# Index staging for the edge gathers moved from GpSimd to ScalarE, and the three-way bf16 split of the node features software-pipelined across ScalarE, VectorE and TensorE

A Trainium2 kernel in raw Bass, reviewed for correctness before it was run.

## The reference

~~~python
import numpy as np
import jax
import jax.numpy as jnp
def _softmax(x, axis=-1):
    return jax.nn.softmax(x, axis=axis)
def _gelu(x):
    return jax.nn.gelu(x, approximate=True)
def _silu(x):
    return jax.nn.silu(x)
def _sigmoid(x):
    return jax.nn.sigmoid(x)
def _layernorm(x, axis=-1, eps=1e-05):
    m = jnp.mean(x, axis=axis, keepdims=True)
    v = jnp.var(x, axis=axis, keepdims=True)
    return (x - m) / jnp.sqrt(v + eps)
def _scatter_add(tgt, idx, src, axis=0):
    return tgt.at[idx].add(src)
def _segment_sum(src, seg, n):
    return jax.ops.segment_sum(src, seg, n)
kernel_name = 'mk_gnn_resnorm_d2_gnn_r32_baa2d3'
def setup_inputs(seed: int=0):
    np.random.seed(seed)
    _w = jnp.asarray
    def _rec_inputs():
        import jax
        import jax.numpy as jnp
        _gk = jax.random.key(seed)
        x = -0.000202 + 1 * jax.random.normal(jax.random.fold_in(_gk, 1), (3125, 128), jnp.float32)
        src = jax.random.randint(jax.random.fold_in(_gk, 2), (100000,), 0, 3125, jnp.int32)
        dst = jax.random.randint(jax.random.fold_in(_gk, 3), (100000,), 0, 3125, jnp.int32)
        _o = jnp.argsort(dst, stable=True)
        src = src[_o]
        dst = dst[_o]
        edge_attr_16 = 0.000254156 + 0.999948 * jax.random.normal(jax.random.fold_in(_gk, 12), (100000, 16), jnp.float32)
        edge_attr_16_n2 = 0.000254156 + 0.999948 * jax.random.normal(jax.random.fold_in(_gk, 13), (100000, 16), jnp.float32)
        return (x, src, dst, edge_attr_16, edge_attr_16_n2)
    x, src, dst, edge_attr_16, edge_attr_16_n2 = _rec_inputs()
    def _L0_gnn_setup():
        import jax, jax.numpy as jnp
        import numpy as np
        N = 50000
        E = 25000
        D_IN = 128
        SH = 16
        EA = 16
        H = 8
        DQ = 64
        DK = 64
        DV = 128
        HID = 64
        def _conv_per_edge(x_src, edge_attr, edge_sh, Wang, Wlin, W1, b1, W2):
            rad = jax.nn.relu(edge_attr @ W1 + b1) @ W2
            g = edge_sh @ Wang.T
            return x_src * g @ Wlin * rad
        key = jax.random.key(seed)
        ks = jax.random.split(key, 20)
        g = lambda k, shape, fan: jax.random.normal(k, shape, jnp.float32) / np.sqrt(fan)
        return {'node_attr': jax.random.normal(ks[0], (N, D_IN), jnp.float32), 'edge_attr': jax.random.normal(ks[1], (E, EA), jnp.float32), 'edge_sh': jax.random.normal(ks[2], (E, SH), jnp.float32), 'Wq': g(ks[3], (D_IN, DQ), D_IN), 'Wang_k': g(ks[4], (D_IN, SH), SH), 'Wlin_k': g(ks[5], (D_IN, DK), D_IN), 'W1k': g(ks[6], (EA, HID), EA), 'b1k': jnp.zeros((HID,), jnp.float32), 'W2k': g(ks[7], (HID, DK), HID), 'Wang_v': g(ks[8], (D_IN, SH), SH), 'Wlin_v': g(ks[9], (D_IN, DV), D_IN), 'W1v': g(ks[10], (EA, HID), EA), 'b1v': jnp.zeros((HID,), jnp.float32), 'W2v': g(ks[11], (HID, DV), HID), 'Wdot': g(ks[12], (DQ // H, DK // H), DQ // H), 'Wout': g(ks[13], (DV, DV), DV), 'edge_index': jax.random.randint(ks[14], (2, E), 0, N, jnp.int64)}
    _L0_gnn_all = _L0_gnn_setup()
    _L0_gnn_in = {k: v for k, v in _L0_gnn_all.items() if k in ('Wq', 'Wang_k', 'Wlin_k', 'W1k', 'b1k', 'W2k', 'Wang_v', 'Wlin_v', 'W1v', 'b1v', 'W2v', 'Wdot', 'Wout')}
    del _L0_gnn_all
    def _L1_gnn_setup():
        import jax, jax.numpy as jnp
        import numpy as np
        N_NODES = 3125
        N_EDGES = 50000
        D = 128
        L = 3
        BN_EPS = 1e-05
        key = jax.random.key(seed)
        ks = jax.random.split(key, 8)
        x = jax.random.normal(ks[0], (N_NODES, D), dtype=jnp.float32)
        edge_src = jax.random.randint(ks[1], (N_EDGES,), 0, N_NODES, dtype=jnp.int32)
        edge_dst = jax.random.randint(ks[2], (N_EDGES,), 0, N_NODES, dtype=jnp.int32)
        scale = 1.0 / np.sqrt(D)
        W1 = jax.random.normal(ks[3], (L, D, D), dtype=jnp.float32) * scale
        b1 = jnp.zeros((L, D), dtype=jnp.float32)
        W2 = jax.random.normal(ks[4], (L, D, D), dtype=jnp.float32) * scale
        b2 = jnp.zeros((L, D), dtype=jnp.float32)
        gamma = jnp.ones((L, D), dtype=jnp.float32)
        beta = jnp.zeros((L, D), dtype=jnp.float32)
        return {'x': x, 'edge_src': edge_src, 'edge_dst': edge_dst, 'W1': W1, 'b1': b1, 'W2': W2, 'b2': b2, 'gamma': gamma, 'beta': beta}
    _L1_gnn_all = _L1_gnn_setup()
    _L1_gnn_in = {k: v for k, v in _L1_gnn_all.items() if k in ('W1', 'b1', 'W2', 'b2', 'gamma', 'beta')}
    del _L1_gnn_all
    return {'x': x, 'src': src, 'dst': dst, 'edge_attr_16': edge_attr_16, 'edge_attr_16_n2': edge_attr_16_n2, 'L0_gnn_Wq': _L0_gnn_in['Wq'], 'L0_gnn_Wang_k': _L0_gnn_in['Wang_k'], 'L0_gnn_Wlin_k': _L0_gnn_in['Wlin_k'], 'L0_gnn_W1k': _L0_gnn_in['W1k'], 'L0_gnn_b1k': _L0_gnn_in['b1k'], 'L0_gnn_W2k': _L0_gnn_in['W2k'], 'L0_gnn_Wang_v': _L0_gnn_in['Wang_v'], 'L0_gnn_Wlin_v': _L0_gnn_in['Wlin_v'], 'L0_gnn_W1v': _L0_gnn_in['W1v'], 'L0_gnn_b1v': _L0_gnn_in['b1v'], 'L0_gnn_W2v': _L0_gnn_in['W2v'], 'L0_gnn_Wdot': _L0_gnn_in['Wdot'], 'L0_gnn_Wout': _L0_gnn_in['Wout'], 'L1_gnn_W1': _L1_gnn_in['W1'], 'L1_gnn_b1': _L1_gnn_in['b1'], 'L1_gnn_W2': _L1_gnn_in['W2'], 'L1_gnn_b2': _L1_gnn_in['b2'], 'L1_gnn_gamma': _L1_gnn_in['gamma'], 'L1_gnn_beta': _L1_gnn_in['beta']}
def reference(x, src, dst, edge_attr_16, edge_attr_16_n2, L0_gnn_Wq, L0_gnn_Wang_k, L0_gnn_Wlin_k, L0_gnn_W1k, L0_gnn_b1k, L0_gnn_W2k, L0_gnn_Wang_v, L0_gnn_Wlin_v, L0_gnn_W1v, L0_gnn_b1v, L0_gnn_W2v, L0_gnn_Wdot, L0_gnn_Wout, L1_gnn_W1, L1_gnn_b1, L1_gnn_W2, L1_gnn_b2, L1_gnn_gamma, L1_gnn_beta):
    import jax
    import jax.numpy as jnp
    def _L0_gnn_ref(node_attr, edge_attr, edge_sh, Wq, Wang_k, Wlin_k, W1k, b1k, W2k, Wang_v, Wlin_v, W1v, b1v, W2v, Wdot, Wout, edge_index):
        import jax, jax.numpy as jnp
        import numpy as np
        N = 50000
        E = 25000
        D_IN = 128
        SH = 16
        EA = 16
        H = 8
        DQ = 64
        DK = 64
        DV = 128
        HID = 64
        def _conv_per_edge(x_src, edge_attr, edge_sh, Wang, Wlin, W1, b1, W2):
            rad = jax.nn.relu(edge_attr @ W1 + b1) @ W2
            g = edge_sh @ Wang.T
            return x_src * g @ Wlin * rad
        src, dst = (edge_index[0], edge_index[1])
        n = node_attr.shape[0]
        e = src.shape[0]
        q = (node_attr @ Wq).reshape(n, H, DQ // H)
        x_src = node_attr[src]
        k = _conv_per_edge(x_src, edge_attr, edge_sh, Wang_k, Wlin_k, W1k, b1k, W2k).reshape(e, H, DK // H)
        v = _conv_per_edge(x_src, edge_attr, edge_sh, Wang_v, Wlin_v, W1v, b1v, W2v).reshape(e, H, DV // H)
        alpha = jnp.einsum('ehq,qk,ehk->eh', q[dst], Wdot, k)
        amax = jax.ops.segment_max(alpha, dst, num_segments=n)
        ealpha = jnp.exp(alpha - amax[dst])
        denom = jax.ops.segment_sum(ealpha, dst, num_segments=n)
        attn = ealpha / denom[dst]
        out = jax.ops.segment_sum(attn[..., None] * v, dst, num_segments=n)
        return out.reshape(n, DV) @ Wout
    def _L1_gnn_ref(x, edge_src, edge_dst, W1, b1, W2, b2, gamma, beta):
        import jax, jax.numpy as jnp
        import numpy as np
        N_NODES = 3125
        N_EDGES = 50000
        D = 128
        L = 3
        BN_EPS = 1e-05
        n = x.shape[0]
        for i in range(W1.shape[0]):
            agg = jax.ops.segment_sum(x[edge_src], edge_dst, num_segments=n)
            h = x + agg
            h = jnp.maximum(h @ W1[i] + b1[i], 0.0) @ W2[i] + b2[i]
            h = jnp.maximum(h, 0.0)
            mean = jnp.mean(h, axis=0)
            var = jnp.mean(jnp.square(h - mean), axis=0)
            x = gamma[i] * (h - mean) * jax.lax.rsqrt(var + BN_EPS) + beta[i]
        return x
    edge_index = jnp.stack([src, dst])
    x = _layernorm(x + _L0_gnn_ref(x, edge_attr_16, edge_attr_16_n2, L0_gnn_Wq, L0_gnn_Wang_k, L0_gnn_Wlin_k, L0_gnn_W1k, L0_gnn_b1k, L0_gnn_W2k, L0_gnn_Wang_v, L0_gnn_Wlin_v, L0_gnn_W1v, L0_gnn_b1v, L0_gnn_W2v, L0_gnn_Wdot, L0_gnn_Wout, edge_index), axis=-1)
    x = _layernorm(x + _L1_gnn_ref(x, src, dst, L1_gnn_W1, L1_gnn_b1, L1_gnn_W2, L1_gnn_b2, L1_gnn_gamma, L1_gnn_beta), axis=-1)
    return x
_drawn_inputs = setup_inputs
def setup_inputs(seed=0):
    import zlib
    import numpy as np
    out = dict(_drawn_inputs(seed))
    spreads = {'L0_gnn_b1k': (0.0, 0.1),
     'L0_gnn_b1v': (0.0, 0.1),
     'L1_gnn_b1': (0.0, 0.1),
     'L1_gnn_b2': (0.0, 0.1),
     'L1_gnn_gamma': (1.0, 0.2),
     'L1_gnn_beta': (0.0, 0.1)}
    factors = {}
    for name, (base, spread) in spreads.items():
        noise = np.random.default_rng([zlib.crc32(name.encode()), seed]).standard_normal(out[name].shape)
        drawn = base * np.exp(spread * noise) if base else spread * noise
        out[name] = jnp.asarray(drawn.astype(out[name].dtype))
    for name, factor in factors.items():
        out[name] = (out[name] * factor).astype(out[name].dtype)
    return out
~~~

## The kernel before

This version passed the check below.

Parts that the change does not touch are left out, as marked.

~~~python
from contextlib import ExitStack
import concourse.bass as bass
from concourse import mybir
F32 = mybir.dt.float32
F16 = mybir.dt.float16
I32 = mybir.dt.int32
BF16 = mybir.dt.bfloat16
ALU = mybir.AluOpType
ACT = mybir.ActivationFunctionType
AX_X = mybir.AxisListType.X
def gnn(nc, x, src, dst, edge_attr, edge_sh, Wq, Wang_k, Wlin_k, W1k, b1k, W2k, Wang_v, Wlin_v, W1v, b1v, W2v,
        Wdot, Wout, L_W1, L_b1, L_W2, L_b2, L_gamma, L_beta, out):
    N, D = x.shape
    E = src.shape[0]
    A = edge_attr.shape[1]
    HID = W1k.shape[1]
    DK = W2k.shape[1]
    HD = Wdot.shape[0]
    H = DK // HD
    DVH = D // H
    L = L_W1.shape[0]
    P = 125
    NB = N // P
    T = E // P
    G = 4
    GE = G * P
    IT = E // (2 * GE)
    CH = 10
    CE = E // CH
    CT = T // CH
    CG = (E // GE) // CH
    CHH = CH * H
    NC = E // GE
    SK = 4
    WA = 20
    NWA = -(-N // WA)
    RA = NC + NWA - 1
    SA = 2 * NC
    QA = SA // SK
    RB = NC + NB - 1
    SB = -(-RB // 16) * 16
    QB = SB // SK
    PW = NB * WA
    GW = 500 // WA
    TERMS = 6
    W_PART = (0, 1, 2, 0, 1, 0)
    PW_T = P + 1
    NV = 8
    BIG = -1.0e30
    W = D + H
    NG = [(g, min(4, NB - g)) for g in range(0, NB, 4)]
    assert N == NB * P and E == IT * 2 * GE and RA <= SA and QA <= 128 and E == CH * CE and GW * WA == 4 * P
    ctx = ExitStack()
    with ctx:
        def sb(name, shape, dt=F32):
            return ctx.enter_context(nc.sbuf_tensor(name, shape, dt))
        def sem(name):
            return ctx.enter_context(nc.semaphore(name))
        def dram(name, shape, dt=F32):
            return nc.dram_tensor(name, shape, dt, kind="Internal").ap()
# ... lines 61 to 63 left out
        DUMMY = 4
# ... lines 65 to 163 left out
        bank = [ctx.enter_context(nc.psum_tensor(f"bank{i}", [128, 512], F32)) for i in range(8)]
# ... lines 165 to 182 left out
        s_qT, s_qTc, s_qn, s_qnc, s_qst = sem("s_qT"), sem("s_qTc"), sem("s_qn"), sem("s_qnc"), sem("s_qst")
        s_idx = [sem(f"s_idx{q}") for q in range(2)]
        s_es = [sem(f"s_es{q}") for q in range(2)]
        s_gx = [sem(f"s_gx{q}") for q in range(2)]
        s_gq = [sem(f"s_gq{q}") for q in range(2)]
        s_vst = [sem(f"s_vst{q}") for q in range(2)]
        s_T, s_gk, s_gv, s_hid, s_E = sem("s_T"), sem("s_gk"), sem("s_gv"), sem("s_hid"), sem("s_E")
        s_sTc, s_xTc, s_hidc, s_radc = sem("s_sTc"), sem("s_xTc"), sem("s_hidc"), sem("s_radc")
        s_x1, s_xr, s_x2, s_x3 = sem("s_x1"), sem("s_xr"), sem("s_x2"), sem("s_x3")
        s_identb, s_wparts, s_wst = sem("s_identb"), sem("s_wparts"), sem("s_wst")
        s_y, s_v, s_t1, s_t2, s_al, s_vfree = (sem("s_y"), sem("s_v"), sem("s_t1"), sem("s_t2"), sem("s_al"),
                                               sem("s_vfree"))
        s_cnt0 = sem("s_cnt0")
        s_afree, s_st = sem("s_afree"), sem("s_st")
        s_pad, s_relaid = sem("s_pad"), sem("s_relaid")
        s_halo, s_dsts, s_alT, s_alc = sem("s_halo"), sem("s_dsts"), sem("s_alT"), sem("s_alc")
        s_endsd, s_endT, s_carT, s_rowE = sem("s_endsd"), sem("s_endT"), sem("s_carT"), sem("s_rowE")
        s_sub, s_exp, s_eT, s_eTc = sem("s_sub"), sem("s_exp"), sem("s_eT"), sem("s_eTc")
        s_vld = [sem(f"s_vld{u}") for u in range(NV)]
        s_cp = sem("s_cp")
        s_oh, s_sc, s_mm, s_acc, s_ready = sem("s_oh"), sem("s_sc"), sem("s_mm"), sem("s_acc"), sem("s_ready")
        s_deg0, s_deg, s_degT, s_flag, s_flagT = sem("s_deg0"), sem("s_deg"), sem("s_degT"), sem("s_flag"), sem("s_flagT")
        s_keepr, s_keepT, s_goal = sem("s_keepr"), sem("s_keepT"), sem("s_goal")
        s_ohA, s_bm, s_cnt, s_cbf, s_cres = sem("s_ohA"), sem("s_bm"), sem("s_cnt"), sem("s_cbf"), sem("s_cres")
        s_adst = [sem(f"s_adst{k}") for k in range(2)]
        s_arst = [sem(f"s_arst{k}") for k in range(2)]
        s_ald = [sem(f"s_ald{k}") for k in range(2)]
        s_main, s_ares, s_agg, s_hT = sem("s_main"), sem("s_ares"), sem("s_agg"), sem("s_hT")
        s_hi, s_r1, s_mid, s_parts, s_xfT = sem("s_hi"), sem("s_r1"), sem("s_mid"), sem("s_parts"), sem("s_xfT")
        s_nm, s_nfT, s_nfc = sem("s_nm"), sem("s_nfT"), sem("s_nfc")
        s_m1, s_m1c, s_m2, s_m2c = sem("s_m1"), sem("s_m1c"), sem("s_m2"), sem("s_m2c")
        s_var, s_sd, s_bn, s_bkT, s_bk, s_xst = (sem("s_var"), sem("s_sd"), sem("s_bn"), sem("s_bkT"), sem("s_bk"),
                                                 sem("s_xst"))
        s_out = sem("s_out")
        def done(g):
            return g + 3
        def one_ago(g):
            return g + 2
        def two_ago(g):
            return g + 1
        def within(g):
            return not isinstance(g, int) or g < NC
        def pair_bank(b):
            return bank[5 + 2 * b][0:P, :].rearrange("p (j c) -> p j c", j=2)
        NA = [(d * GW, min(GW, NWA - d * GW)) for d in range(-(-NWA // GW))]
        NGRP = len(NG)
        v_c = v_table.rearrange("(c p j) f -> c p (j f)", p=P, j=G)
        assert len(NA) == NGRP
        LG = [(l, d) for l in range(L) for d in range(NGRP)]
        block = ctx.enter_context(nc.Block())
        @block.sync
        def _(sp):
            with nc.allow_non_contiguous_dma(reason="one value for each chunk"):
                sp.dma_start(first_dst[:, :], dst.rearrange("(o c e) -> o c e", o=1, e=GE)[:, :, 0]).then_inc(s_fd, 16)
            sp.wait_ge(s_deg0, 1)
            sp.dma_start(deg0.bitcast(I32), dst.rearrange("(p e) -> p e", p=100)).then_inc(s_deg, 16)
            sp.dma_start(deg1.bitcast(I32)[0:99, :], dst[256:256 + 99000].rearrange("(p e) -> p e", p=99)).then_inc(s_deg, 16)
            sp.dma_start(deg1.bitcast(I32)[99:100, 0:E - 99256], dst[99256:E].rearrange("(p e) -> p e", p=1)).then_inc(s_deg, 16)
            sp.dma_start(x_nm[:, :, :], x.rearrange("(b p) f -> p b f", p=P)).then_inc(s_x, 16)
            sp.wait_ge(s_zero, 1)
            loads = [(Wq_sb[:, :], Wq), (Wlk[:, :], Wlin_k), (Wlv[:, :], Wlin_v),
# ... lines 244 to 251 left out
            with nc.allow_non_contiguous_dma(reason="two numbers for each step"):
                for k, q in enumerate((QA, QB)):
                    for w, tab in enumerate((c_i[k], w_i[k])):
                        sp.dma_start(walk_dram[k, w, 0:SK * q].rearrange("(k q) -> q k", k=SK), tab[:, :]).then_inc(s_walkst, 16)
# ... lines 256 to 277 left out
            def load_idx(i, q):
                at = bass.ds((2 * i + q) * G, G)
                sp.dma_start(idx_src[:, at], one(src_v, i)[0, q]).then_inc(s_idx[q], 16)
                sp.dma_start(idx_dst[:, at], one(dst_v, i)[0, q]).then_inc(s_idx[q], 16)
            def load_es(i, q):
                sp.dma_start(es[:, q, :, 0, :], one(ea_v, i)[0, q]).then_inc(s_es[q], 16)
# ... lines 284 to 296 left out
            for q in range(2):
                sp.wait_ge(s_idx[q], 32)
                load_idx(1, q)
                sp.wait_ge(s_xr, q + 1)
                load_es(1, q)
            def refill(i):
                for q in range(2):
                    if within(2 * i + q + 4):
                        sp.wait_ge(s_idx[q], 32 * i + 64)
                        sp.sem_inc(s_pad, 1)
                        load_idx(i + 2, q)
# ... lines 308 to 316 left out
            sp.wait_ge(s_halo, 1)
            sp.wait_ge(s_al, 2 * IT + 2)
            dview = bufR[0:CHH, :].bitcast(I32)
            for c in range(CH):
# ... lines 321 to 326 left out
            with sp.Fori(0, SB // NV) as i:
                for u in range(0, NV, 2):
                    c = sp.value_load(walkB[0:1, 0, bass.ds(NV * i + u, 1)], min_val=0, max_val=NC - 1)
                    sp.wait_ge(s_sc, NV * i + u + 1)
                    sp.sem_inc(s_pad, 1)
                    sp.dma_start(v_ring[:, u, :], v_c[bass.ds(c, 1)][0]).then_inc(s_vld[u], 16)
            def residue(n):
                w0, nw = NA[n % NGRP]
# ... lines 335 to 338 left out
            for n, (l, d) in enumerate(LG):
# ... lines 340 to 344 left out
                else:
                    sp.wait_ge(s_ready, 1)
                sp.dma_start(adj_sb[n % 2][:, 0:nw, :], adj[w0:w0 + nw].rearrange("w p c -> p w c")).then_inc(s_ald[n % 2], 16)
                if n >= 1:
                    residue(n - 1)
            residue(len(LG) - 1)
            sp.wait_ge(s_ready, 2)
            sp.dma_start(out.rearrange("(b p) f -> p b f", p=P),
                         tmp2.rearrange("p (b f) -> p b f", b=NB)).then_inc(s_out, 16)
            sp.wait_ge(s_out, 16)
        @block.gpsimd
        def _(pool):
# ... lines 357 to 361 left out
            pool.iota(iota_pair_i[:, :], pattern=[[1, PW]], base=0, channel_multiplier=0).then_inc(s_iota, 1)
            for k, q in enumerate((QA, QB)):
                pool.iota(step_i[k][:, :], pattern=[[q, SK]], base=0, channel_multiplier=1).then_inc(s_iota, 1)
            pool.iota(chunk_i[:, :], pattern=[[1, NC]], base=0, channel_multiplier=0).then_inc(s_iota, 1)
            pool.iota(dummy_i[:, :], pattern=[[0, SA // DUMMY], [1, DUMMY]], base=NWA, channel_multiplier=0).then_inc(s_iota, 1)
            pool.wait_ge(s_steps, 1)
            for rws, table, ci in ((srcR, src, c_i[0]), (dstR, dst, c_i[0]), (dstRB, dst, c_i[1])):
                for k in range(SK):
                    pool.indirect_dma_start(rws[:, k, :].bitcast(I32), None, table.rearrange("(c e) -> c e", e=GE),
                                            bass.IndirectOffsetOnAxis(ap=ci[:, k:k + 1], axis=0)).then_inc(s_rows, 16)
            pool.wait_ge(s_qst, 16)
            def gather_x(i, q, g):
                pool.wait_ge(s_idx[q], 32 * i + 32)
                pool.wait_ge(s_T, two_ago(g))
                pool.tensor_copy(idx_slot[:, q, 0:G], idx_src[:, bass.ds(g * G, G)]).then_inc(s_cp, 1)
                pool.wait_ge(s_cp, g + 1 if isinstance(g, int) and g < 2 else 2 * g - 1)
                pool.sem_inc(s_pad, 1)
                for j in range(G):
                    pool.indirect_dma_start(xg[:, q * G + j, :], None, x,
                                            bass.IndirectOffsetOnAxis(ap=idx_slot[:, q, j:j + 1], axis=0)).then_inc(s_gx[q], 16)
            def gather_q(i, q, g):
                pool.wait_ge(s_al, two_ago(g))
                pool.tensor_copy(idx_slot[:, q, G:2 * G], idx_dst[:, bass.ds(g * G, G)]).then_inc(s_cp, 1)
                pool.wait_ge(s_cp, 2 * g + 4 if within(g + 2) else g + NC + 1)
                pool.sem_inc(s_pad, 1)
                for j in range(G):
                    pool.indirect_dma_start(qg[:, q * G + j, :], None, q_table,
                                            bass.IndirectOffsetOnAxis(ap=idx_slot[:, q, G + j:G + j + 1], axis=0)).then_inc(s_gq[q], 16)
            gather_x(0, 0, 0)
            gather_x(0, 1, 1)
            with pool.Fori(0, IT - 1) as i:
                for q in range(2):
                    gather_x(i + 1, q, 2 * i + q + 2)
                    gather_q(i, q, 2 * i + q)
            for q in range(2):
                gather_q(IT - 1, q, NC - 2 + q)
            pool.sem_inc(s_sc, NV)
            pool.wait_ge(s_eTc, CG // 2 + CG)
            with pool.Fori(0, SB // NV) as i:
                cs = [pool.value_load(walkB[0:1, 0, bass.ds(NV * i + u, 1)], min_val=0, max_val=NC - 1) for u in range(NV)]
                for u in range(NV):
                    pool.wait_ge(s_mm, NV * i + u + 1)
                    pool.wait_ge(s_vld[u], 16 * i + 16)
                    e = alpha_em[:, bass.ds(cs[u] * (G * H), G * H)].rearrange("p (j h) -> p j h", j=G)
                    pool.tensor_copy(gs[:, u % 4, :, D:W], e)
                    pool.tensor_tensor(gs[:, u % 4, :, 0:D].rearrange("p j (h v) -> p j h v", h=H),
# ... lines 408 to 410 left out
        def _(act):
            for s in (s_sTc, s_xTc, s_hidc, s_radc):
                act.sem_inc(s, 2)
            act.wait_ge(s_wangT, 1)
            act.copy(W_src[:, 1:3, :], bank[7][0:A, 0:2 * D].rearrange("p (w f) -> p w f", w=2)).then_inc(s_wang, 1)
            for k, (g, m) in enumerate(NG):
                act.wait_ge(s_xnT, k + 1)
                act.copy(fT[:, g * P:(g + m) * P], bank[k % 2][:, 0:m * P]).then_inc(s_xn, 1)
            for k, (g, m) in enumerate(NG):
                act.wait_ge(s_qT, k + 1)
                act.copy(h1T[0:DK, g * P:(g + m) * P], bank[2 + k % 2][0:DK, 0:m * P]).then_inc(s_qTc, 1)
            def copies(g, q):
                act.wait_ge(s_T, done(g))
                act.wait_ge(s_hid, two_ago(g))
                act.copy(sT[:, q, :, :].rearrange("p w (j e) -> p (w j) e", j=G), turned[:, :, 0:P]).then_inc(s_sTc, 1)
                act.wait_ge(s_y, two_ago(g))
                act.copy(xT[:, q, :], bank[0][:, 0:GE]).then_inc(s_xTc, 1)
            def part1(i, q, g):
                act.wait_ge(s_es[q], 32 * i + 32)
                act.wait_ge(s_T, two_ago(g))
                act.copy(es_parts[:, q, :, 0:3, :],
                         es[:, q, :, :, :].rearrange("p j w a -> p (j w) a").unsqueeze(2).to_broadcast([P, 2 * G, 3, A])).then_inc(s_x1, 1)
            def part2(q, g):
                act.wait_ge(s_xr, g + 1)
                act.copy(es_parts[:, q, :, 3:5, :],
                         es_rest[:, q, :, :].unsqueeze(2).to_broadcast([P, 2 * G, 2, A])).then_inc(s_x2, 1)
            def relu(g, q):
                act.wait_ge(s_hid, done(g))
                act.wait_ge(s_E, two_ago(g))
                act.activation(hidT[:, q, :], bank[1][:, 0:GE], ACT.Relu, bias=b1c[:, 0:1]).then_inc(s_hidc, 1)
            def rads(g, q):
                act.wait_ge(s_E, done(g))
                act.wait_ge(s_al, two_ago(g))
                for b in range(2):
                    r = act.copy(rad[:, q, 2 * b:2 * b + 2, :], pair_bank(b)[:, :, 0:DK + D])
                r.then_inc(s_radc, 1)
            over = {}
            def put(n, k):
                w = act.value_load(goal[0:1, bass.ds(n, 1)], min_val=0, max_val=NWA + DUMMY - 1)
                act.wait_ge(s_cbf, n + 3)
                act.sem_inc(s_pad, 1)
                act.dma_start(adj[bass.ds(w, 1)][0], cnt_bf[:, k, :]).then_inc(s_adst[k], 16)
                with act.If(over["reg"]):
                    act.wait_ge(s_cres, n + 1)
                    act.sem_inc(s_pad, 1)
                    act.dma_start(adj_res[bass.ds(w, 1)][0], cnt_res[:, k, :]).then_inc(s_arst[k], 16)
                act.sem_inc(s_pad, 1)
            act.wait_ge(s_goal, 1)
            act.wait_ge(s_flag, 1)
            over["reg"] = act.value_load(flag_i[0:1, 0:1], min_val=0, max_val=1)
            act.sem_inc(s_cbf, 2)
            act.wait_ge(s_cnt0, 1)
            for k in range(2):
                act.dma_start(adj[NWA + 2 + k], cnt_bf[:, k, :]).then_inc(s_adst[k], 16)
                act.dma_start(adj_res[NWA + 2 + k], cnt_res[:, k, :]).then_inc(s_arst[k], 16)
            def slot(i, q):
                g = 2 * i + q
                first = isinstance(g, int) and g == 0
                if within(g + 3):
                    part1(i + 1 + q, 1 - q, g + 3)
                if within(g + 1):
                    relu(g + 1, 1 - q)
                if not first:
                    narrow_put(2 * g - 2, 0, g - 1)
                if within(g + 3):
                    part2(1 - q, g + 3)
                rads(g, q)
                if within(g + 2):
                    copies(g + 2, q)
                if not first:
                    narrow_put(2 * g - 1, 1, g - 1)
            def narrow_put(n, k, m):
                act.wait_ge(s_cnt, n + 3)
                act.wait_ge(s_adst[k], 16 * m + 16)
                act.copy(cnt_bf[:, k, :], cnt[:, k, :]).then_inc(s_cbf, 1)
                put(n, k)
            for q in range(2):
                part1(0, q, q)
                part2(q, q)
            copies(0, 0)
            relu(0, 0)
            part1(1, 0, 2)
            copies(1, 1)
            part2(0, 2)
            for q in range(2):
                slot(0, q)
            with act.Fori(1, IT - 2) as i:
                for q in range(2):
                    slot(i, q)
            for i in (IT - 2, IT - 1):
                for q in range(2):
                    slot(i, q)
            for k in range(2):
                narrow_put(SA - 2 + k, k, NC - 1)
            for k in range(2):
                act.wait_ge(s_adst[k], 16 * NC + 16)
                act.wait_ge(s_arst[k], 16)
            with act.If(over["reg"]):
                for k in range(2):
                    act.wait_ge(s_arst[k], 16 * NC + 16)
                act.sem_inc(s_pad, 1)
            act.sem_inc(s_afree, 1)
# ... lines 513 to 519 left out
            with act.Fori(0, SB // NV) as i:
                for u in range(1, NV, 2):
                    c = act.value_load(walkB[0:1, 0, bass.ds(NV * i + u, 1)], min_val=0, max_val=NC - 1)
                    act.wait_ge(s_sc, NV * i + u + 1)
                    act.sem_inc(s_pad, 1)
                    act.dma_start(v_ring[:, u, :], v_c[bass.ds(c, 1)][0]).then_inc(s_vld[u], 16)
            base = {"nf": 0}
            def features():
                for k, (g, m) in enumerate(NG):
                    act.wait_ge(s_nfT, base["nf"] + k + 1)
                    act.copy(fT[:, g * P:(g + m) * P], bank[k % 2][:, 0:m * P]).then_inc(s_nfc, 1)
                base["nf"] += len(NG)
            def root(n, sd, var, scale):
                act.wait_ge(s_var, n)
                act.activation(sd, var, ACT.Sqrt, bias=eps[0:sd.shape[0], 0:1], scale=scale).then_inc(s_sd, 1)
            features()
            root(1, st25[:, 2, :], st25[:, 1, :], 1.0 / D)
            for k, (g, m) in enumerate(NG):
                act.wait_ge(s_nfT, NGRP + k + 1)
                act.copy(fT[:, g * P:(g + m) * P], bank[k % 2][:, 0:m * P]).then_inc(s_nfc, 1)
            def split(n, g, m, of):
                act.copy(parts[:, g:g + m, 0, :], of).then_inc(s_hi, 1)
                act.wait_ge(s_r1, n + 1)
                act.copy(parts[:, g:g + m, 1, :], rest[:, n % 2, 0:m * D].rearrange("p (b f) -> p b f", b=m)).then_inc(s_mid, 1)
            for k, (g, m) in enumerate(NG):
                act.wait_ge(s_ready, 1)
                split(k, g, m, x_nm[:, g:g + m, :])
            for l in range(L):
                for k, (g, m) in enumerate(NG):
                    act.wait_ge(s_m1, l * NGRP + k + 1)
                    act.activation(h1T[:, g * P:(g + m) * P], bank[2 + k % 2][:, 0:m * P], ACT.Relu,
                                   bias=Lvec[:, 0, l:l + 1]).then_inc(s_m1c, 1)
                    act.wait_ge(s_m2, l * NGRP + k + 1)
                    act.activation(h2T[:, g * P:(g + m) * P], bank[4 + k % 2][:, 0:m * P], ACT.Relu,
                                   bias=Lvec[:, 1, l:l + 1]).then_inc(s_m2c, 1)
                root(l + 2, st1[:, 3:4], bn2[:, 1:2], 1.0)
                if l < L - 1:
                    for k, (g, m) in enumerate(NG):
                        act.wait_ge(s_bkT, l * NGRP + k + 1)
                        split((l + 1) * NGRP + k, g, m, bank[6 + k % 2][0:P, 0:m * D].rearrange("p (b f) -> p b f", b=m))
            root(L + 2, st25[:, 2, :], st25[:, 1, :], 1.0 / D)
        @block.tensor
        def _(pe):
            for s in (s_T, s_hid, s_E):
                pe.sem_inc(s, 2)
            pe.sem_inc(s_mm, 4)
            pe.sem_inc(s_bm, 2)
            pe.wait_ge(s_ident, 1)
            pe.wait_ge(s_start, 1)
            pe.matmul(bank[5][0:QA, 0:2 * NC], lhsT=ones[:, 0:QA], rhs=start_row[:, :, :].rearrange("o w c -> o (w c)"),
                      start=True, stop=True).then_inc(s_startB, 1)
            pe.wait_ge(s_degT, 1)
# ... lines 572 to 576 left out
            pe.wait_ge(s_x, 16)
            for k, (g, m) in enumerate(NG):
                if k >= 2:
                    pe.wait_ge(s_xn, k - 1)
# ... lines 581 to 583 left out
            for k, (g, m) in enumerate(NG):
# ... lines 585 to 587 left out
                pe.matmul(bank[2 + k % 2][0:DK, 0:m * P], lhsT=Wq_sb[:, :], rhs=fT[:, g * P:(g + m) * P],
                          start=True, stop=True).then_inc(s_qT, 1)
            pe.wait_ge(s_qTc, len(NG))
            for k, g in enumerate(range(0, NB, 8)):
                if k >= 1:
# ... lines 593 to 600 left out
            for tab, q in ((dlA, QA), (srcR, QA), (dstRB, QB)):
                pe.wait_ge(s_rowsF, 1 if q == QA else 2)
                for k in range(SK):
                    if n >= 2:
# ... lines 605 to 613 left out
            def turn(i, q, g, first=False):
# ... lines 615 to 624 left out
                for j in range(G):
                    mm = pe.transpose(bank[0][:, j * P:(j + 1) * P], xg[:, q * G + j, :], ident[0:P, 0:P])
                mm.then_inc(s_T, 1)
            def features(q, g):
                pe.wait_ge(s_sTc, done(g))
# ... lines 630 to 634 left out
            def edges(q, g):
                pe.wait_ge(s_y, done(g))
                pe.wait_ge(s_hidc, done(g))
                pe.wait_ge(s_al, one_ago(g))
                pe.wait_ge(s_radc, one_ago(g))
                for j in range(G):
# ... lines 641 to 672 left out
            for k in range(CG):
                if k >= 2:
                    pe.wait_ge(s_alc if k % 2 else s_eTc, k // 2)
                for j in range(G):
                    mm = pe.transpose(bank[k % 2][0:CHH, j * P:(j + 1) * P], relaid[:, (k * G + j) * CHH:(k * G + j + 1) * CHH], ident[0:P, 0:P])
# ... lines 678 to 715 left out
            for k, (g, m) in enumerate(NG):
# ... lines 717 to 721 left out
                mm.then_inc(s_qn, 1)
            pe.wait_ge(s_ready, 1)
            for k, (g, m) in enumerate(NG):
                if k >= 2:
# ... lines 726 to 757 left out
            for l in range(L):
                pe.wait_ge(s_parts, (l + 1) * NGRP)
                for d in range(NGRP):
                    n = l * NGRP + d
# ... lines 762 to 769 left out
                    if d >= 1:
                        mlp1(l, d - 1)
                    if d >= 2:
                        mlp2(l, d - 2)
                mlp1(l, NGRP - 1)
                mlp2(l, NGRP - 2)
                mlp2(l, NGRP - 1)
                for k, (g, m) in enumerate(NG):
                    pe.wait_ge(s_bn, NGRP + l * NGRP + k + 1)
                    if l * NGRP + k >= 2:
                        pe.wait_ge(s_bk, l * NGRP + k - 1)
                    for b in range(m):
                        mm = pe.transpose(bank[6 + k % 2][0:P, b * D:(b + 1) * D], fT[:, (g + b) * P:(g + b + 1) * P], ident[:, :])
                    mm.then_inc(s_bkT, 1)
        @block.vector
        def _(dve):
            chain = [0]
            def link(ins):
                chain[0] += 1
                ins.then_inc(s_d, 1)
                dve.wait_ge(s_d, chain[0])
            for s in (s_y, s_al):
                dve.sem_inc(s, 2)
            dve.sem_inc(s_acc, 4)
# ... lines 794 to 808 left out
            C = 12582912.0
            def window(o, of, size, k):
                link(dve.tensor_scalar(o, of, (size - 1) / 2.0, 1.0 / size, ALU.subtract, ALU.mult))
                link(dve.tensor_scalar(o, o, C, None, ALU.add))
# ... lines 813 to 882 left out
            def gated(q, g):
                dve.wait_ge(s_xTc, done(g))
                dve.wait_ge(s_hid, done(g))
                dve.wait_ge(s_E, two_ago(g))
                dve.tensor_tensor(yk[:, q, :], xT[:, q, :], bank[2][:, 0:GE], ALU.mult)
                dve.tensor_tensor(yv[:, q, :], xT[:, q, :], bank[3][:, 0:GE], ALU.mult).then_inc(s_y, 1)
            def finish(i, q, g):
# ... lines 890 to 901 left out
                dve.reduce_sum(alpha_em[:, bass.ds(g * (G * H), G * H)],
                               kt[:, q, :, :].rearrange("p j (h k) -> p (j h) k", h=H), axis=AX_X).then_inc(s_al, 1)
            def mark(n, k):
                dve.wait_ge(s_bm, n + 1)
# ... lines 906 to 909 left out
            def take(n, k):
# ... lines 911 to 913 left out
                dve.scalar_tensor_tensor(out=cnt[:, k, :], in0=cnt[:, 1 - k, :], scalar=keep[:, bass.ds(n, 1)],
                                         in1=bank[4 - 4 * k][0:P, 0:PW], op0=ALU.mult, op1=ALU.add).then_inc(s_cnt, 1)
            def drop(*steps):
                with dve.If(over):
                    for n, k, m in steps:
                        dve.wait_ge(s_cbf, n + 3)
                        dve.wait_ge(s_cnt, n + 3)
                        dve.wait_ge(s_arst[k], 16 * m + 16)
                        dve.tensor_tensor(cnt_res[:, k, :], cnt[:, k, :], cnt_bf[:, k, :], ALU.subtract).then_inc(s_cres, 1)
                dve.sem_inc(s_pad, 1)
            over = dve.value_load(flag_i[0:1, 0:1], min_val=0, max_val=1)
# ... lines 925 to 928 left out
            def rest1(q, g):
                dve.wait_ge(s_x1, g + 1)
                dve.tensor_tensor(es_rest[:, q, :, :], es[:, q, :, :, :].rearrange("p j w a -> p (j w) a"),
                                  es_parts[:, q, :, 0, :], ALU.subtract).then_inc(s_xr, 1)
            def part3(q, g):
                dve.wait_ge(s_x2, g + 1)
                dve.tensor_tensor(es_parts[:, q, :, 5, :], es_rest[:, q, :, :], es_parts[:, q, :, 3, :],
                                  ALU.subtract).then_inc(s_x3, 1)
            def slot(i, q):
                g = 2 * i + q
# ... lines 939 to 972 left out
            drop((SA - 1, 1, NC - 1))
            dve.wait_ge(s_al, 2 * IT + 2)
            dve.wait_ge(s_afree, 1)
            dve.wait_ge(s_vfree, 2 * IT + 2)
            dve.wait_ge(s_bm, SA + 2)
            dve.tensor_copy(relaid.rearrange("p (t c h) -> p t c h", c=CH, h=H),
# ... lines 979 to 994 left out
            FIRST, LAST, INNER, LINK = range(4)
# ... lines 996 to 1017 left out
            link(dve.tensor_tensor_scan(run[:, ::-1], pen[:, CE:0:-1], run[:, ::-1], carry[:, 1:2], ALU.add, ALU.max))
            dve.tensor_tensor(al, al, run, ALU.subtract).then_inc(s_sub, 1)
            for k in range(CG):
                dve.wait_ge(s_eT, k + 1)
# ... lines 1022 to 1024 left out
            def prepare(i, u):
                st = 4 * i + u
                dve.wait_ge(s_mm, st + 1)
                dve.tensor_tensor(oh[:, u, :, :], iota_row[0:P, :].unsqueeze(1).to_broadcast([P, G, P]),
                                  dstB[:, bass.ds(st, 1), :].rearrange("p o j -> p (o j)").unsqueeze(2).to_broadcast([P, G, P]),
                                  ALU.is_equal).then_inc(s_oh, 1)
            def add(i, u, b):
                st = 4 * i + u
                dve.wait_ge(s_acc, st + 4)
                dve.wait_ge(s_mm, st + 5)
                o = acc[:, bass.ds(b, 1), :]
                dve.tensor_tensor(o, bank[u][0:P, 0:W].unsqueeze(1), o, ALU.add).then_inc(s_acc, 1)
            def block_of(i, u):
                return dve.value_load(walkB[0:1, 1, bass.ds(4 * i + u, 1)], min_val=0, max_val=NB - 1)
# ... lines 1039 to 1047 left out
            for u in range(4):
                if u < 2:
                    prepare(end, u + 2)
                add(end, u, block_of(end, u))
            def blocks(a):
                return a.rearrange("p (b f) -> p b f", b=NB)
            def spread(a):
                return a.unsqueeze(2).to_broadcast([P, NB, D])
            def layernorm(n, y, o):
# ... lines 1057 to 1060 left out
                link(dve.tensor_tensor(sq, y, y, ALU.mult))
                dve.reduce_sum(st25[:, 1, :], blocks(sq), axis=AX_X).then_inc(s_var, 1)
                dve.wait_ge(s_sd, n)
                link(dve.reciprocal(st25[:, 3, :], st25[:, 2, :]))
                dve.tensor_tensor(o, blocks(y), spread(st25[:, 3, :]), ALU.mult).then_inc(s_ready, 1)
            dve.wait_ge(s_acc, SB + 4)
            link(dve.tensor_scalar(rden[:, :].rearrange("p (b h) -> p b h", b=NB), acc[:, :, D:W], 0.5, None, ALU.max))
# ... lines 1068 to 1071 left out
                                        rden[:, b * H:(b + 1) * H].unsqueeze(2).to_broadcast([P, H, D // H]), ALU.mult)
            mul.then_inc(s_nm, 1)
            for k, (g, m) in enumerate(NG):
                dve.wait_ge(s_qn, len(range(0, NB, 8)) + k + 1)
                dve.tensor_tensor(tmp2[:, g * D:(g + m) * D], bank[2 + k % 2][0:P, 0:m * D],
                                  x_nm[:, g:g + m, :].rearrange("p b f -> p (b f)"), ALU.add).then_inc(s_bn, 1)
            dve.wait_ge(s_bn, len(NG))
            layernorm(1, tmp2, x_nm[:, :, :])
            dve.wait_ge(s_ready, 1)
            def split(n, g, m, of):
                r = rest[:, n % 2, 0:m * D].rearrange("p (b f) -> p b f", b=m)
                dve.wait_ge(s_hi, n + 1)
                dve.tensor_tensor(r, of, parts[:, g:g + m, 0, :], ALU.subtract).then_inc(s_r1, 1)
                dve.wait_ge(s_mid, n + 1)
                return dve.tensor_tensor(parts[:, g:g + m, 2, :], r, parts[:, g:g + m, 1, :], ALU.subtract)
            for k, (g, m) in enumerate(NG):
                split(k, g, m, x_nm[:, g:g + m, :]).then_inc(s_parts, 1)
            for l in range(L):
                for k, (g, m) in enumerate(NG):
                    n = l * NGRP + k
                    dve.wait_ge(s_agg, n + 1)
                    if l == 0:
                        dve.wait_ge(s_nfc, NGRP + k + 1)
                    dve.tensor_tensor(fT[:, g * P:(g + m) * P], bank[n % 2][:, 0:m * P], fT[:, g * P:(g + m) * P], ALU.add).then_inc(s_hT, 1)
                    if k >= 3:
                        dve.wait_ge(s_m2c, n - 2)
                        g3, m3 = NG[k - 3]
                        dve.bn_stats(bn6[:, k - 3, :], h2T[:, g3 * P:(g3 + m3) * P]).then_inc(s_st, 1)
                for k in range(NGRP - 3, NGRP):
                    dve.wait_ge(s_m2c, l * NGRP + k + 1)
                    g3, m3 = NG[k]
                    dve.bn_stats(bn6[:, k, :], h2T[:, g3 * P:(g3 + m3) * P]).then_inc(s_st, 1)
                dve.wait_ge(s_st, (l + 1) * NGRP)
                dve.bn_aggr(bn2[:, :], bn6[:, :, :].rearrange("p k s -> p (k s)")).then_inc(s_var, 1)
                dve.wait_ge(s_sd, l + 2)
                link(dve.reciprocal(st1[:, 4:5], st1[:, 3:4]))
                link(dve.tensor_tensor(st1[:, 5:6], st1[:, 4:5], Lvec[:, 2, l:l + 1], ALU.mult))
                dve.wait_ge(s_m1, (l + 1) * NGRP)
                link(dve.tensor_scalar(h2T, h2T, bn2[:, 0:1], None, ALU.subtract))
                for k, (g, m) in enumerate(NG):
                    e = slice(g * P, (g + m) * P)
                    dve.tensor_scalar(fT[:, e], h2T[:, e], st1[:, 5:6], Lvec[:, 3, l:l + 1], ALU.mult, ALU.add).then_inc(s_bn, 1)
                for k, (g, m) in enumerate(NG):
                    dve.wait_ge(s_bkT, l * NGRP + k + 1)
                    rows_ = bank[6 + k % 2][0:P, 0:m * D].rearrange("p (b f) -> p b f", b=m)
                    if l < L - 1:
                        last = split((l + 1) * NGRP + k, g, m, rows_)
                        last.then_inc(s_parts, 1)
                        dve.wait_ge(s_parts, (l + 1) * NGRP + k + 1)
                        dve.sem_inc(s_bk, 1)
                    else:
                        link(dve.tensor_tensor(blocks(tmp2)[:, g:g + m, :], rows_, x_nm[:, g:g + m, :], ALU.add))
                        dve.sem_inc(s_bk, 1)
            layernorm(L + 2, tmp2, blocks(tmp2))
_INS = ['x', 'src', 'dst', 'edge_attr_16', 'edge_attr_16_n2', 'L0_gnn_Wq', 'L0_gnn_Wang_k', 'L0_gnn_Wlin_k', 'L0_gnn_W1k',
        'L0_gnn_b1k', 'L0_gnn_W2k', 'L0_gnn_Wang_v', 'L0_gnn_Wlin_v', 'L0_gnn_W1v', 'L0_gnn_b1v', 'L0_gnn_W2v', 'L0_gnn_Wdot',
        'L0_gnn_Wout', 'L1_gnn_W1', 'L1_gnn_b1', 'L1_gnn_W2', 'L1_gnn_b2', 'L1_gnn_gamma', 'L1_gnn_beta']
_OUTS = [((3125, 128), 'float32')]
def kernel(**inputs):
    import numpy as _np
    import concourse.bacc as _bacc
    from concourse import mybir as _mybir
# ... lines 1134 to 1136 left out
    for name in _INS:
        a = _np.ascontiguousarray(inputs[name])
        arrays[f"in_{name}_dram"] = a
        args.append(nc.dram_tensor(f"in_{name}_dram", a.shape, _mybir.dt.from_np(a.dtype), kind="ExternalInput").ap())
    for i, (shape, dtype) in enumerate(_OUTS):
        dt = _mybir.dt.from_np(_np.dtype(dtype))
        args.append(nc.dram_tensor(f"out_{i}_dram", shape, dt, kind="ExternalOutput").ap())
# ... lines 1144 to 1147 left out
~~~

## The change

The small copies that stage source and destination indices for the indirect gathers move off the GpSimd queue to ScalarE. Each kind gets its own counting semaphore, so GpSimd only waits and issues gathers. The hi/mid/lo split of the node features is skewed by one group, so ScalarE rounds group k while VectorE and ScalarE finish group k-1. TensorE now reuses a transpose bank as soon as the residual has been read from it, and the last layer drops its per-group chaining in favour of one final wait.

~~~diff
--- before.py
+++ after.py
@@ -198,9 +198,9 @@
         s_halo, s_dsts, s_alT, s_alc = sem("s_halo"), sem("s_dsts"), sem("s_alT"), sem("s_alc")
         s_endsd, s_endT, s_carT, s_rowE = sem("s_endsd"), sem("s_endT"), sem("s_carT"), sem("s_rowE")
         s_sub, s_exp, s_eT, s_eTc = sem("s_sub"), sem("s_exp"), sem("s_eT"), sem("s_eTc")
         s_vld = [sem(f"s_vld{u}") for u in range(NV)]
-        s_cp = sem("s_cp")
+        s_idx_x, s_idx_q = sem("s_idx_x"), sem("s_idx_q")
         s_oh, s_sc, s_mm, s_acc, s_ready = sem("s_oh"), sem("s_sc"), sem("s_mm"), sem("s_acc"), sem("s_ready")
         s_deg0, s_deg, s_degT, s_flag, s_flagT = sem("s_deg0"), sem("s_deg"), sem("s_degT"), sem("s_flag"), sem("s_flagT")
         s_keepr, s_keepT, s_goal = sem("s_keepr"), sem("s_keepT"), sem("s_goal")
         s_ohA, s_bm, s_cnt, s_cbf, s_cres = sem("s_ohA"), sem("s_bm"), sem("s_cnt"), sem("s_cbf"), sem("s_cres")
@@ -228,8 +228,10 @@
         NGRP = len(NG)
         v_c = v_table.rearrange("(c p j) f -> c p (j f)", p=P, j=G)
         assert len(NA) == NGRP
         LG = [(l, d) for l in range(L) for d in range(NGRP)]
+        def back_rows(k, g, m):
+            return bank[6 + k % 2][0:P, 0:m * D].rearrange("p (b f) -> p b f", b=m)
         block = ctx.enter_context(nc.Block())
         @block.sync
         def _(sp):
             with nc.allow_non_contiguous_dma(reason="one value for each chunk"):
@@ -369,33 +371,28 @@
                 for k in range(SK):
                     pool.indirect_dma_start(rws[:, k, :].bitcast(I32), None, table.rearrange("(c e) -> c e", e=GE),
                                             bass.IndirectOffsetOnAxis(ap=ci[:, k:k + 1], axis=0)).then_inc(s_rows, 16)
             pool.wait_ge(s_qst, 16)
-            def gather_x(i, q, g):
-                pool.wait_ge(s_idx[q], 32 * i + 32)
-                pool.wait_ge(s_T, two_ago(g))
-                pool.tensor_copy(idx_slot[:, q, 0:G], idx_src[:, bass.ds(g * G, G)]).then_inc(s_cp, 1)
-                pool.wait_ge(s_cp, g + 1 if isinstance(g, int) and g < 2 else 2 * g - 1)
+            def gather_x(q, g):
+                pool.wait_ge(s_idx_x, g + 1)
                 pool.sem_inc(s_pad, 1)
                 for j in range(G):
                     pool.indirect_dma_start(xg[:, q * G + j, :], None, x,
                                             bass.IndirectOffsetOnAxis(ap=idx_slot[:, q, j:j + 1], axis=0)).then_inc(s_gx[q], 16)
-            def gather_q(i, q, g):
-                pool.wait_ge(s_al, two_ago(g))
-                pool.tensor_copy(idx_slot[:, q, G:2 * G], idx_dst[:, bass.ds(g * G, G)]).then_inc(s_cp, 1)
-                pool.wait_ge(s_cp, 2 * g + 4 if within(g + 2) else g + NC + 1)
+            def gather_q(q, g):
+                pool.wait_ge(s_idx_q, g + 1)
                 pool.sem_inc(s_pad, 1)
                 for j in range(G):
                     pool.indirect_dma_start(qg[:, q * G + j, :], None, q_table,
                                             bass.IndirectOffsetOnAxis(ap=idx_slot[:, q, G + j:G + j + 1], axis=0)).then_inc(s_gq[q], 16)
-            gather_x(0, 0, 0)
-            gather_x(0, 1, 1)
+            gather_x(0, 0)
+            gather_x(1, 1)
             with pool.Fori(0, IT - 1) as i:
                 for q in range(2):
-                    gather_x(i + 1, q, 2 * i + q + 2)
-                    gather_q(i, q, 2 * i + q)
+                    gather_x(q, 2 * i + q + 2)
+                    gather_q(q, 2 * i + q)
             for q in range(2):
-                gather_q(IT - 1, q, NC - 2 + q)
+                gather_q(q, NC - 2 + q)
             pool.sem_inc(s_sc, NV)
             pool.wait_ge(s_eTc, CG // 2 + CG)
             with pool.Fori(0, SB // NV) as i:
                 cs = [pool.value_load(walkB[0:1, 0, bass.ds(NV * i + u, 1)], min_val=0, max_val=NC - 1) for u in range(NV)]
@@ -418,8 +415,19 @@
                 act.copy(fT[:, g * P:(g + m) * P], bank[k % 2][:, 0:m * P]).then_inc(s_xn, 1)
             for k, (g, m) in enumerate(NG):
                 act.wait_ge(s_qT, k + 1)
                 act.copy(h1T[0:DK, g * P:(g + m) * P], bank[2 + k % 2][0:DK, 0:m * P]).then_inc(s_qTc, 1)
+            def index_x(i, q, g):
+                act.wait_ge(s_idx[q], 32 * i + 32)
+                act.wait_ge(s_T, two_ago(g))
+                act.copy(idx_slot[:, q, 0:G], idx_src[:, bass.ds(g * G, G)]).then_inc(s_idx_x, 1)
+            def index_q(i, q, g):
+                act.wait_ge(s_idx[q], 32 * i + 32)
+                act.wait_ge(s_al, two_ago(g))
+                act.copy(idx_slot[:, q, G:2 * G], idx_dst[:, bass.ds(g * G, G)]).then_inc(s_idx_q, 1)
+            index_x(0, 0, 0)
+            index_x(0, 1, 1)
+            index_q(0, 0, 0)
             def copies(g, q):
                 act.wait_ge(s_T, done(g))
                 act.wait_ge(s_hid, two_ago(g))
                 act.copy(sT[:, q, :, :].rearrange("p w (j e) -> p (w j) e", j=G), turned[:, :, 0:P]).then_inc(s_sTc, 1)
@@ -466,8 +474,12 @@
             def slot(i, q):
                 g = 2 * i + q
                 first = isinstance(g, int) and g == 0
                 if within(g + 3):
+                    index_x(i + 1 + q, 1 - q, g + 3)
+                if within(g + 1):
+                    index_q(i + q, 1 - q, g + 1)
+                if within(g + 3):
                     part1(i + 1 + q, 1 - q, g + 3)
                 if within(g + 1):
                     relu(g + 1, 1 - q)
                 if not first:
@@ -488,8 +500,9 @@
                 part1(0, q, q)
                 part2(q, q)
             copies(0, 0)
             relu(0, 0)
+            index_x(1, 0, 2)
             part1(1, 0, 2)
             copies(1, 1)
             part2(0, 2)
             for q in range(2):
@@ -536,15 +549,20 @@
             root(1, st25[:, 2, :], st25[:, 1, :], 1.0 / D)
             for k, (g, m) in enumerate(NG):
                 act.wait_ge(s_nfT, NGRP + k + 1)
                 act.copy(fT[:, g * P:(g + m) * P], bank[k % 2][:, 0:m * P]).then_inc(s_nfc, 1)
-            def split(n, g, m, of):
-                act.copy(parts[:, g:g + m, 0, :], of).then_inc(s_hi, 1)
-                act.wait_ge(s_r1, n + 1)
-                act.copy(parts[:, g:g + m, 1, :], rest[:, n % 2, 0:m * D].rearrange("p (b f) -> p b f", b=m)).then_inc(s_mid, 1)
-            for k, (g, m) in enumerate(NG):
-                act.wait_ge(s_ready, 1)
-                split(k, g, m, x_nm[:, g:g + m, :])
+            def split(n0, of, wait):
+                for k in range(NGRP + 1):
+                    if k < NGRP:
+                        g, m = NG[k]
+                        wait(k)
+                        act.copy(parts[:, g:g + m, 0, :], of(k, g, m)).then_inc(s_hi, 1)
+                    if k >= 1:
+                        g, m = NG[k - 1]
+                        act.wait_ge(s_r1, n0 + k)
+                        act.copy(parts[:, g:g + m, 1, :],
+                                 rest[:, (n0 + k - 1) % 2, 0:m * D].rearrange("p (b f) -> p b f", b=m)).then_inc(s_mid, 1)
+            split(0, lambda k, g, m: x_nm[:, g:g + m, :], lambda k: act.wait_ge(s_ready, 1))
             for l in range(L):
                 for k, (g, m) in enumerate(NG):
                     act.wait_ge(s_m1, l * NGRP + k + 1)
                     act.activation(h1T[:, g * P:(g + m) * P], bank[2 + k % 2][:, 0:m * P], ACT.Relu,
@@ -553,11 +571,9 @@
                     act.activation(h2T[:, g * P:(g + m) * P], bank[4 + k % 2][:, 0:m * P], ACT.Relu,
                                    bias=Lvec[:, 1, l:l + 1]).then_inc(s_m2c, 1)
                 root(l + 2, st1[:, 3:4], bn2[:, 1:2], 1.0)
                 if l < L - 1:
-                    for k, (g, m) in enumerate(NG):
-                        act.wait_ge(s_bkT, l * NGRP + k + 1)
-                        split((l + 1) * NGRP + k, g, m, bank[6 + k % 2][0:P, 0:m * D].rearrange("p (b f) -> p b f", b=m))
+                    split((l + 1) * NGRP, back_rows, lambda k: act.wait_ge(s_bkT, l * NGRP + k + 1))
             root(L + 2, st25[:, 2, :], st25[:, 1, :], 1.0 / D)
         @block.tensor
         def _(pe):
             for s in (s_T, s_hid, s_E):
@@ -775,10 +791,12 @@
                 mlp2(l, NGRP - 2)
                 mlp2(l, NGRP - 1)
                 for k, (g, m) in enumerate(NG):
                     pe.wait_ge(s_bn, NGRP + l * NGRP + k + 1)
-                    if l * NGRP + k >= 2:
-                        pe.wait_ge(s_bk, l * NGRP + k - 1)
+                    if k >= 2 and l < L - 1:
+                        pe.wait_ge(s_r1, (l + 1) * NGRP + k - 1)
+                    elif k >= 2:
+                        pe.wait_ge(s_bk, k - 1)
                     for b in range(m):
                         mm = pe.transpose(bank[6 + k % 2][0:P, b * D:(b + 1) * D], fT[:, (g + b) * P:(g + b + 1) * P], ident[:, :])
                     mm.then_inc(s_bkT, 1)
         @block.vector
@@ -1077,16 +1095,21 @@
                                   x_nm[:, g:g + m, :].rearrange("p b f -> p (b f)"), ALU.add).then_inc(s_bn, 1)
             dve.wait_ge(s_bn, len(NG))
             layernorm(1, tmp2, x_nm[:, :, :])
             dve.wait_ge(s_ready, 1)
-            def split(n, g, m, of):
-                r = rest[:, n % 2, 0:m * D].rearrange("p (b f) -> p b f", b=m)
-                dve.wait_ge(s_hi, n + 1)
-                dve.tensor_tensor(r, of, parts[:, g:g + m, 0, :], ALU.subtract).then_inc(s_r1, 1)
-                dve.wait_ge(s_mid, n + 1)
-                return dve.tensor_tensor(parts[:, g:g + m, 2, :], r, parts[:, g:g + m, 1, :], ALU.subtract)
-            for k, (g, m) in enumerate(NG):
-                split(k, g, m, x_nm[:, g:g + m, :]).then_inc(s_parts, 1)
+            def split(n0, of):
+                for k in range(NGRP + 1):
+                    if k < NGRP:
+                        g, m = NG[k]
+                        r = rest[:, (n0 + k) % 2, 0:m * D].rearrange("p (b f) -> p b f", b=m)
+                        dve.wait_ge(s_hi, n0 + k + 1)
+                        dve.tensor_tensor(r, of(k, g, m), parts[:, g:g + m, 0, :], ALU.subtract).then_inc(s_r1, 1)
+                    if k >= 1:
+                        g, m = NG[k - 1]
+                        r = rest[:, (n0 + k - 1) % 2, 0:m * D].rearrange("p (b f) -> p b f", b=m)
+                        dve.wait_ge(s_mid, n0 + k)
+                        dve.tensor_tensor(parts[:, g:g + m, 2, :], r, parts[:, g:g + m, 1, :], ALU.subtract).then_inc(s_parts, 1)
+            split(0, lambda k, g, m: x_nm[:, g:g + m, :])
             for l in range(L):
                 for k, (g, m) in enumerate(NG):
                     n = l * NGRP + k
                     dve.wait_ge(s_agg, n + 1)
@@ -1110,19 +1133,15 @@
                 link(dve.tensor_scalar(h2T, h2T, bn2[:, 0:1], None, ALU.subtract))
                 for k, (g, m) in enumerate(NG):
                     e = slice(g * P, (g + m) * P)
                     dve.tensor_scalar(fT[:, e], h2T[:, e], st1[:, 5:6], Lvec[:, 3, l:l + 1], ALU.mult, ALU.add).then_inc(s_bn, 1)
+                if l < L - 1:
+                    split((l + 1) * NGRP, back_rows)
+                    continue
                 for k, (g, m) in enumerate(NG):
                     dve.wait_ge(s_bkT, l * NGRP + k + 1)
-                    rows_ = bank[6 + k % 2][0:P, 0:m * D].rearrange("p (b f) -> p b f", b=m)
-                    if l < L - 1:
-                        last = split((l + 1) * NGRP + k, g, m, rows_)
-                        last.then_inc(s_parts, 1)
-                        dve.wait_ge(s_parts, (l + 1) * NGRP + k + 1)
-                        dve.sem_inc(s_bk, 1)
-                    else:
-                        link(dve.tensor_tensor(blocks(tmp2)[:, g:g + m, :], rows_, x_nm[:, g:g + m, :], ALU.add))
-                        dve.sem_inc(s_bk, 1)
+                    dve.tensor_tensor(blocks(tmp2)[:, g:g + m, :], back_rows(k, g, m), x_nm[:, g:g + m, :], ALU.add).then_inc(s_bk, 1)
+                dve.wait_ge(s_bk, NGRP)
             layernorm(L + 2, tmp2, blocks(tmp2))
 _INS = ['x', 'src', 'dst', 'edge_attr_16', 'edge_attr_16_n2', 'L0_gnn_Wq', 'L0_gnn_Wang_k', 'L0_gnn_Wlin_k', 'L0_gnn_W1k',
         'L0_gnn_b1k', 'L0_gnn_W2k', 'L0_gnn_Wang_v', 'L0_gnn_Wlin_v', 'L0_gnn_W1v', 'L0_gnn_b1v', 'L0_gnn_W2v', 'L0_gnn_Wdot',
         'L0_gnn_Wout', 'L1_gnn_W1', 'L1_gnn_b1', 'L1_gnn_W2', 'L1_gnn_b2', 'L1_gnn_gamma', 'L1_gnn_beta']
~~~

## The check

The check is the build for the chip, then a run in the instruction-level simulator with its race detector on. The run must end, and the outputs must be finite and agree with the reference within bounds. The ways it can end:

A. it passes
B. a data race: two accesses to the same memory (SBUF, PSUM or DRAM) that nothing orders, a PSUM bank conflict among them
C. a semaphore race: a wait that different increments can meet, or an increment or clear that is not ordered with a wait and can change what the wait sees
D. deadlock or hang: instructions wait on each other for ever, whether the build finds the cycle, the simulator stops, or the run times out
E. NaN or inf turns up in an output or on the way
F. wrong values: finite, but they differ from the reference by more than the check allows
G. a read of memory that was never written or still holds another tile's data, or an access out of bounds
H. the build refuses the kernel: no space, an operand or instruction that the hardware rules do not allow, or a check of the builder such as low-precision accumulation
I. the chip stops the program with an error

## The review, before the run

**Index staging, counts.** ScalarE issues `index_x` for 0, 1 and 2 in the preamble, then `g+3` in each slot with `within(g+3)`, which covers 3..NC-1. `index_q` is issued for 0, then `g+1` up to NC-1. Both run in rising g on one engine, so `pool.wait_ge(s_idx_x, g + 1)` and the `s_idx_q` wait each name exactly one copy. GpSimd issues x0, x1, then x(2i+q+2), q(2i+q), then the last two q, so every g appears once. The (i, q) arguments fit: g+3 from q=0 is (i+1, 1) and from q=1 is (i+2, 0).

**Index staging, buffers.** `idx_slot[:, q, 0:G]` is rewritten after `s_T >= two_ago(g)`, meaning the transposes of g-2 are done and its gather has landed. The same wait, carried through `s_idx_x`, protects `xg`. For q, `s_al >= two_ago(g)` does the same for `qg`. `idx_src` and `idx_dst` are indexed by the whole chunk number and are not recycled. The wait of 32 per trip on `s_idx[q]` covers both loads, and SP never issues the next pair before that count. Indices stay below 3125, so an fp32 Copy on ScalarE is exact.

**Deadlock on ScalarE.** This deserves the least trust.
- `index_x(g+3)` waits for `s_T` of g+1, which `part1` in the same slot already required. Its index load should precede the `load_es` that `part1` needs.
- `index_q(g+1)` is new at the head of slot g and waits for `finish(g-1)`. That needs `rads(g-1)` from slot g-1 and `gather_q(g-1)`, whose index was staged in slot g-2. `edges(g)`, and so `rads(g)`, already needed `finish(g-1)`; only the position is earlier.
- A cycle would close if VectorE placed `rest1(g+3)` or `part3(g+3)` before `finish(g-1)`. The slot body is not shown, but `finish(i, q, g)` beside g = 2i+q suggests otherwise.
- A `drop` before `finish` could also close a cycle, but it runs only when the overflow flag is set. These small random edge counts should not set it.

**Preamble.** `index_x(0)`, `index_x(1)` and `index_q(0)` need 1, 2 and 1, and the initial increments of 2 satisfy them. They wait otherwise only on SP's first index loads. `index_x(2)` needs 64 on `s_idx[0]`, and SP issues that load after 32 with no later ScalarE input.

**Split pipeline.** ScalarE runs hi0, hi1, mid0, hi2, mid1 and so on. VectorE runs r0, r1, p0, r2, p1. TensorE's t(k) needs r(k-2). No cycle: hi2 needs t2, which needs r0, which needs hi0. Each split gives NGRP = 7 increments of `s_hi`, `s_r1`, `s_mid` and `s_parts`, so 7, 14, 21 match `s_parts >= (l+1)*NGRP`.

**`rest`, two slots.** r(k) overwrites r(k-2). VectorE has already waited `s_mid` for k-2, so ScalarE's read is finished. Its own read p(k-2) directly precedes r(k) in the in-order queue. That is a same-engine write-after-read with no semaphore. The skill's vector-engine page warns of the read-after-write case, and that case, r(k-1) into p(k-1), is ordered through `s_mid`.

**PSUM banks 6 and 7.** For k >= 2, `s_r1 >= (l+1)*7 + k-1` means r(k-2) has completed, hence hi(k-2) too. For k < 2 in a later layer, the `s_parts` wait at the layer's head covers the previous users. ScalarE and VectorE reads of one bank are serial through `s_hi`. In the last layer `s_bk` starts at 0, and `k - 1` matches. `dve.wait_ge(s_bk, NGRP)` orders `tmp2` before the layernorm.

**Other.** Within each `parts` block, hi, r, mid and lo are fully ordered. Shapes and arithmetic are unchanged, and one extra semaphore fits.

Chances: A 79%, B 7%, C 2%, D 6%, E 1%, F 2%, G 1%, H 2%, I 0%.
Forecast: A.

## The result

The version failed with a data race.

~~~text
RaceCondition: Single-core race (core 0)
WRITE(bufA) without proper synchronization with prior op READ(bufA) which is DVE instruction #6097, but this WRITE is only synchronized with DVE instructions through #6095.
Prior Instruction I-7942 : DVE TensorTensor wait:S[s_mid]>=1 out=[dt.bfloat16@bufP_set+256:[[10002, 125], [384, 4], [1, 128]]] in=[dt.float32@bufA_set+6250:[[10000, 125], [1, 512]], dt.bfloat16@bufP_set+128:[[10002, 125], [384, 4], [1, 128]]] op=AluOpType.subtract  update:S[s_parts]++1
Current Instruction I-7944 : DVE TensorTensor wait:S[s_hi]>=3 out=[dt.float32@bufA_set+6250:[[10000, 125], [1, 512]]] in=[dt.float32@x_nm_set+1024:[[3200, 125], [1, 512]], dt.bfloat16@bufP_set+3072:[[10002, 125], [384, 4], [1, 128]]] op=AluOpType.subtract  update:S[s_r1]++1
~~~

## The repair

A later version passed the same check. Against the failing version:

~~~diff
--- before.py
+++ after.py
@@ -1096,18 +1096,20 @@
             dve.wait_ge(s_bn, len(NG))
             layernorm(1, tmp2, x_nm[:, :, :])
             dve.wait_ge(s_ready, 1)
             def split(n0, of):
                 for k in range(NGRP + 1):
                     if k < NGRP:
                         g, m = NG[k]
                         r = rest[:, (n0 + k) % 2, 0:m * D].rearrange("p (b f) -> p b f", b=m)
                         dve.wait_ge(s_hi, n0 + k + 1)
+                        if n0 + k >= 2:
+                            dve.wait_ge(s_parts, n0 + k - 1)
                         dve.tensor_tensor(r, of(k, g, m), parts[:, g:g + m, 0, :], ALU.subtract).then_inc(s_r1, 1)
                     if k >= 1:
                         g, m = NG[k - 1]
                         r = rest[:, (n0 + k - 1) % 2, 0:m * D].rearrange("p (b f) -> p b f", b=m)
                         dve.wait_ge(s_mid, n0 + k)
                         dve.tensor_tensor(parts[:, g:g + m, 2, :], r, parts[:, g:g + m, 1, :], ALU.subtract).then_inc(s_parts, 1)
             split(0, lambda k, g, m: x_nm[:, g:g + m, :])
             for l in range(L):
                 for k, (g, m) in enumerate(NG):
~~~

## Why

**The fault.** `rest` has two slots, and residual n goes to slot n % 2. In VectorE's new `split`, trip k first writes `r` for group k. It then reads the other slot to form the low part of group k-1, which increments `s_parts`. Call these r(k) and p(k-1). The queue order is r(0), r(1), p(0), r(2), p(1), and so on, so r(k) overwrites the slot that p(k-2) has just read. The only wait between p(k-2) and r(k) is `dve.wait_ge(s_hi, n0 + k + 1)`.

**The pair in the message.** The prior instruction waits `S[s_mid]>=1`. That is `n0 + k` with n0 = 0 and k = 1, so it is p(0). The current one waits `S[s_hi]>=3`. That is `n0 + k + 1` with k = 2, so it is r(2). Its input offset agrees: `x_nm_set+1024` is block 8 of 128 columns, and `NG[2]` starts at block 8. Both touch `bufA_set+6250`, the same slot.

**What the wait proves.**
- ScalarE's new order is hi(0), hi(1), mid(0), hi(2), mid(1).
- `s_hi >= 3` therefore says that mid(0) was passed.
- mid(0) waited `act.wait_ge(s_r1, n0 + k)` with k = 1, so r(0) is complete.
- p(0)'s own wait on `s_mid` proves the same and no more.
- Nothing VectorE has waited for proves that r(1) or p(0) is complete.

The message says the write is synchronized through #6095 and the read is #6097. This fits r(0), r(1) and p(0) as 6095, 6096 and 6097. That matching is an inference from the queue order.

**Why the earlier version passed.** There the queue held r(0), p(0), r(1), p(1), r(2). ScalarE issued hi(2) only after mid(1), which waited for r(1), and r(1) stood behind p(0) in VectorE's queue. The order came through the residual semaphore without a wait of its own. The skew put r(1) in front of p(0) and let hi(2) go before mid(1), so that path now stops at r(0), which stands before p(0) in the queue. In the layer loop the change also deleted `dve.wait_ge(s_parts, (l + 1) * NGRP + k + 1)`, which had ordered the same pair explicitly.

**The repair.** The lines `if n0 + k >= 2:` and `dve.wait_ge(s_parts, n0 + k - 1)` hold r(k) until the low parts through global number n0 + k - 2 have completed. For k = 2 and n0 = 0 the wait is `s_parts >= 1`, which is p(0) itself. It cannot deadlock, because that instruction always stands earlier in the same queue. It adds real completion order between the read and the overwrite, so in the checker's model it is a cure. The guard skips only the first two residuals, which have no earlier residual in their slot.

By reading, the same gap exists at k = 2 to 6 of each of the three `split` calls. The run stopped at the first. At k = 0 and 1 of the later calls the new wait looks redundant. TensorE's `pe.wait_ge(s_parts, (l + 1) * NGRP)` and VectorE's `dve.wait_ge(s_agg, n + 1)` already order the previous layer's reads. Dropping it there is not run.

**What has nothing to do with it.** The repair leaves the move of the index copies to ScalarE, the `s_r1` wait for the transpose banks and the `s_bk` counting as they were, and the repaired version passes. None of these needed a change. The evidence does not settle how far a chip would let the two VectorE instructions overlap.

## On a chip

Nothing shown settles whether it would do harm on a chip. The skill's VectorE page (perf modes) measures stale data only for a same-engine read after write with no semaphore, and here the later instruction overwrites what the earlier one reads; the page also says that a next instruction which is not held starts before the pipe has emptied, so queue order is not shown to be a guarantee.

## The review in hindsight

The review found the exact pair: "Its own read p(k-2) directly precedes r(k) in the in-order queue. That is a same-engine write-after-read with no semaphore." It then closed the point because the skill page's warning concerns read-after-write. That assumed, without checking, that queue order counts as synchronization for this hazard. The check was a race detector, and what it needed was a completion seen through a wait.

The code offered two signs. The old layer loop waited on `s_parts` on VectorE itself, and the change deleted that wait. Tracing `s_hi >= n0 + k + 1` back through ScalarE's new order ends at r(k-2), which stands before p(k-2) in VectorE's queue: two places for k = 2, three for larger k. The same trace in the old order ends at r(k-1), which stood after p(k-2). That comparison would have shown the lost edge.

The review placed its least trust in a ScalarE deadlock and gave B 7%. Its judgement that the index staging, the counts and the banks are sound is borne out by the repaired version, which keeps them and passes.

## What to carry to other kernels

When a loop is skewed by one step, recheck every double-buffered slot: name the last reader of the slot, then trace the writer's wait back to the last instruction it proves complete, and see whether the reader stands at or before it in its queue. An order that used to follow from another semaphore can vanish when two instructions swap places. In this run the race detector did not accept in-order issue on VectorE as protection for an overwrite after a read, so look for a wait in front of the writer that proves, directly or through another engine, that the reader has completed. Where a queue does not complete in order, as with DMAs, a later instruction's increment may not prove that, and the reader's own increment is the safe one to look for.
